# A change to a kernel

A Trainium2 kernel in raw Bass. Each change is traced through the code before it is run; then its result is given, and at the end why.

## The inputs

From the reference program:

~~~python
kernel_name = 'mk_gnn_preln_d4_gnn_r16_a83d61'
~~~

The reference program's inputs, by name, type and shape:

~~~text
x: float32 [3125, 128]
src: int32 [50000]
dst: int32 [50000]
edge_weight: float32 [50000]
L0_gnn_W0: float32 [128, 64]
L0_gnn_b0: float32 [64]
L0_gnn_W1: float32 [128, 64]
L0_gnn_b1: float32 [64]
L0_gnn_fc0: float32 [64, 1]
L0_gnn_bf0: float32 [1]
L0_gnn_fc1: float32 [64, 1]
L0_gnn_bf1: float32 [1]
L1_gnn_W_lin: float32 [128, 128]
L1_gnn_b_lin: float32 [128]
L1_gnn_W_att: float32 [256, 4]
L1_gnn_b_att: float32 [4]
L2_gnn_Wq1: float32 [128, 512]
L2_gnn_bq1: float32 [512]
L2_gnn_Wk1: float32 [128, 512]
L2_gnn_bk1: float32 [512]
L2_gnn_Wv1: float32 [128, 512]
L2_gnn_bv1: float32 [512]
L2_gnn_Ws1: float32 [128, 512]
L2_gnn_bs1: float32 [512]
L2_gnn_Wq2: float32 [512, 256]
L2_gnn_bq2: float32 [256]
L2_gnn_Wk2: float32 [512, 256]
L2_gnn_bk2: float32 [256]
L2_gnn_Wv2: float32 [512, 256]
L2_gnn_bv2: float32 [256]
L2_gnn_Ws2: float32 [512, 128]
L2_gnn_bs2: float32 [128]
L3_gnn_ln_gamma: float32 [128]
L3_gnn_ln_beta: float32 [128]
L3_gnn_W: float32 [128, 256]
L3_gnn_b: float32 [128]
~~~

## The kernel

This version passes the check below. Parts that the changes do not touch are left out, as marked.

~~~python
import concourse.bass as bass
from concourse import mybir
from contextlib import ExitStack
class Steps:
    def __init__(self, eng, sem, i, per, first=0):
        self.eng, self.sem, self.start, self.per, self.n = eng, sem, i * per + first, per, 0
    def did(self, ins):
        self.n += 1
        ins.then_inc(self.sem, 1)
    def link(self, ins):
        self.did(ins)
        self.eng.wait_ge(self.sem, self.start + self.n)
    def end(self):
        assert self.n == self.per, (self.n, self.per)
def gnn_stack(nc, a, out):
    f32, bf16, i32 = mybir.dt.float32, mybir.dt.bfloat16, mybir.dt.int32
    ALU, ACT, AX = mybir.AluOpType, mybir.ActivationFunctionType, mybir.AxisListType.X
    ds = bass.ds
    x_in, src_in, dst_in, w_in = a["x"], a["src"], a["dst"], a["edge_weight"]
    P, F = 128, 128
    N, E = x_in.shape[0], src_in.shape[0]
    NB = -(-N // P)
    NFULL = N // P
    NREST = N - NFULL * P
    NP = NB * P
    J = 400
    HU = 8
# ... lines 28 to 31 left out
    S4 = 4
    U = S4 * HU
    G = -(-(E // P + NB) // U)
    T = G * U
    TQ = T // 4
    TP = T + 1 + (P * J - E) // P
    CB = 5
    CH = NB // CB
    CN = CB * P
    BIG = float(2.0 ** 120)
# ... lines 42 to 52 stand in the diff
    WN = 32
# ... lines 54 to 59 left out
    with ctx:
        def sb(name, shape, dt=f32):
            return ctx.enter_context(nc.sbuf_tensor(name, shape, dt))
        def sem(name):
            return ctx.enter_context(nc.semaphore(name))
        def dram(name, shape, dt=f32):
            return nc.dram_tensor(name, shape, dt, kind="Internal").ap()
        RW = (3, 2)
        rec_dram = [dram("rec_by_src", [P * TP, RW[0]]), dram("rec_by_dst", [P * TP, RW[1]])]
        loT_dram = [dram("loT_src", [J, P], bf16), dram("loT_dst", [J, P], bf16)]
# ... lines 70 to 75 stand in the diff
        t_h2 = dram("t_h2", [NP, F])
# ... lines 77 to 81 left out
        acc = sb("acc", [P, NB, 512])
# ... lines 83 to 86 left out
        alpha = sb("alpha", [P, T, 4])
        ident = sb("ident", [P, P])
        iota_f = sb("iota_f", [P, P])
        pidx = sb("pidx", [P, 1])
# ... lines 91 to 94 left out
        def view(base, at, shape, dt=f32):
# ... lines 96 to 107 left out
        def carve(at, shape, dt=f32):
            return view(work, at, shape, dt)
# ... lines 110 to 112 left out
        ring140 = carve(0, [U, 140])
# ... lines 114 to 118 left out
        l0_small = carve(9920, [6, 32])
        relB = carve(10240, [2, HU * P], bf16)
# ... lines 121 to 133 left out
        assert (NB - 1) * 4 * PER + PER <= STRIP
# ... lines 135 to 145 stand in the diff
        base_lo = carve(10496, [2, HU * 25], bf16)
# ... lines 147 to 169 left out
        relF = bigf[:, t0 + 4 * T:t0 + 5 * T]
# ... lines 171 to 173 left out
        relTs = view(bigf, o1, [4, P], bf16)
        dloTs = view(bigf, o1 + 256, [4, P], bf16)
# ... lines 176 to 198 left out
        node_pos = sb("node_pos", [P, NB], i32)
        deg = [sb("degree_out", [P, NB]), sb("degree_in", [P, NB])]
# ... lines 201 to 215 left out
        XR = 4 * P
# ... lines 217 to 221 left out
        tot = view(accf, 3076, [4, XR])
        pw = view(accf, 5124, [4, XR])
        run = view(accf, 7172, [4, XR])
        keyR = accf[:, 9220:9220 + XR]
# ... lines 226 to 228 left out
        shown = carve(0, [XR, 8])
# ... lines 230 to 232 left out
        hT = carve(1920, [CN])
# ... lines 234 to 239 left out
        ps = ctx.enter_context(nc.psum_tensor("ps", [P, 8, 512], f32))
        psf = ps[:, :, :].rearrange("p a b -> p (a b)")
# ... lines 242 to 244 left out
        records_sum = ps[:, 7, 0:T]
# ... lines 246 to 252 stand in the diff
        tmN = sb("tmN", [P, NB])
        rest = view(accf, 12000, [NB, 4])
# ... lines 255 to 258 left out
        q2 = bigf[:, 0:2 * NP].rearrange("p (b f) -> p b f", f=256)
# ... lines 260 to 266 stand in the diff
        ws2 = carve(9600, [4, 128])
# ... lines 268 to 278 left out
        bv_part = carve(6528, [512], bf16)
# ... lines 280 to 291 left out
        bv4 = view(h2T, 2688, [4, 128])[0:12]
# ... lines 293 to 299 stand in the diff
        qk_b = sb("qk_b", [P, 4])
# ... lines 301 to 304 left out
        bf_b = sb("bf_b", [P, 2])
# ... lines 306 to 308 left out
        s_w0 = sem("weights0_loaded")
        s_pad = sem("pads_set")
        s_filled = sem("rec_dram_filled")
        s_sc = [sem(f"scattered{k}") for k in range(NS)]
        s_cp = sem("scatter_slots_filled")
        s_scd = sem("scatter_order_done")
        s_gate = sem("gate")
        s_rec = sem("rec_back")
        s_relf = sem("rel_compact")
        s_relp = sem("rel_transposed")
        s_rele = sem("rel_evac")
        s_relw = sem("rel_written")
# ... lines 321 to 323 left out
        s_dloB = s_rows[2:4]
        s_gath = [sem(f"gathered{k}") for k in range(S4)]
        s_out = sem("out_written")
        s_wt = sem("weights_loaded")
        s_wT = sem("weights_transposed")
        s_wTe = sem("weights_transposed_copied")
        NWT = 38
# ... lines 331 to 340 left out
        def ph(name):
            if name not in made:
# ... lines 343 to 349 stand in the diff
        RING = {"L1C": 0, "L2A": HALVES, "L2C": 2 * HALVES, "L2D": 3 * HALVES + XH, "L2F": 4 * HALVES + XH}
        CLOSED = {"L0h1": 1, "L0h2": 2, "L1C": 3, "L2F": 4, "L3": 5}
        KEPT = {"v1": 1, "L0h1": 2, "L1C": 3, "L2C": 4}
        SCORED = {"L1": 1, "L2A": 2, "L2D": 3}
        BANKS = [range(b, min(b + 4, NB)) for b in range(0, NB, 4)]
        NBK = len(BANKS)
        TURNED = {"n0": 0, "n1": CH + 1, "n2": CH + NBK + 2, "n3": 2 * CH + NBK + 3, "n4": 3 * CH + NBK + 4}
# ... lines 357 to 368 left out
        SENT = [[NG // NS - (h == NS - 1), GROUPS_BY_DST // NS + (h < GROUPS_BY_DST % NS)] for h in range(NS)]
        VALUES = [sum(SENT[g]) * HU * 16 + CB * 16 for g in range(NS)]
# ... lines 371 to 383 left out
        def half_no(i, h):
            return i * S4 + h
# ... lines 386 to 408 left out
        def loaded_blocks(engine, o, i, h):
            return [b for c in (0, QU) for b in nc.values_load_multi_w_load_instructions(
                blk[o][0:1, ds(i * U + h * HU + c, QU)], engines=[engine], min_val=0, max_val=NB - 1,
                skip_runtime_bounds_check_because="the sort counts block ends and takes the minimum with NB - 1")[1]]
        def tiles_of(i, h):
            return ds(i * U + h * HU, HU)
        def each_half(eng, half):
            with eng.Fori(0, G) as i:
                for h in range(S4):
                    half(i, h)
# ... lines 419 to 424 left out
        def ahead(eng, first, then):
            first(0, 0)
            with eng.Fori(0, G - 1) as i:
                for h in range(S4):
                    first(*((i, h + 1) if h < S4 - 1 else (i + 1, 0)))
                    then(i, h)
            for h in range(S4):
                if h < S4 - 1:
                    first(G - 1, h + 1)
# ... lines 434 to 439 stand in the diff
            for to, edges, loaded in ((kI, src_in, ph("sources_loaded")), (oI, dst_in, s_key), (wF, w_in, s_key)):
                sp.dma_start(to[:, 0:JM], edges[0:P * JM].rearrange("(p j) -> p j", j=JM)).then_inc(loaded, 16)
                sp.dma_start(to[0:EP, JM:JE], edges[P * JM:E].rearrange("(p j) -> p j", j=HU)).then_inc(loaded, 16)
# ... lines 443 to 492 left out
            def records_back(o):
                sp.wait_ge(s_scd, o + 1)
# ... lines 495 to 532 stand in the diff
                sp.wait_ge(ph("node_filled"), FILLED["n2"] + i + 1)
# ... lines 534 to 633 left out
        def _(pool):
# ... lines 635 to 649 left out
            def gate(s, n):
                pool.wait_ge(s, n)
                pool.sem_inc(s_gate, 1)
            def scatter(o):
# ... lines 654 to 668 left out
                def group(i, h, nxt, free):
                    gate(s_cp, (o * (NG - 1) + i * NS + h) * 2 + 2)
                    send(h, range(0, QU))
                    if nxt:
                        slots(*nxt, free)
                    send(h, range(QU, HU))
                last = max(SENT[h][o] for h in range(NS)) - 1
                final = sum(SENT[h][o] > last for h in range(NS))
# ... lines 677 to 683 stand in the diff
                    group(last, h, (last, h + 1) if h < final - 1 else None, True)
# ... lines 685 to 690 stand in the diff
                    pool.sem_inc(ph("ring_free"), S4)
                def slots(i, h, again):
                    if again:
                        pool.wait_ge(s_gath[h], (r * G + i) * HU * 16)
                        pool.sem_inc(s_gate, 1)
                    nc.gpsimd.tensor_copy(idx_slot[:, h * HU:(h + 1) * HU],
                                          rec[o][:, tiles_of(i, h), 0].bitcast(i32)).then_inc(ph("indices"), 1)
                def fetch(h, ks):
                    for k in ks:
                        to = kv_slots(h)[:, k, :] if name == "L2D" else landing[:, h * HU + k, 0:width]
                        nc.gpsimd.indirect_dma_start(
                            to, None, table,
                            bass.IndirectOffsetOnAxis(ap=idx_slot[:, h * HU + k:h * HU + k + 1], axis=0)).then_inc(s_gath[h], 16)
                def half(i, h, nxt, again):
                    gate(ph("indices"), r * G * S4 + half_no(i, h) + 1)
                    if name in RING:
                        gate(ph("ring_free"), RING[name] + half_no(i, h) + 1)
                        if name == "L2A" and not (isinstance(i, int) and i == 0):
                            gate(s_rows[h], copied(i - 1, h))
                        if name == "L2D" and not (isinstance(i, int) and i == 0):
                            gate(s_rows[h], values_copied(i - 1, h))
                        if name == "L2D" and isinstance(i, int) and i == 0 and h >= 2:
                            gate(ph("n2b_evac"), NB + 2 + (h - 1) * HU)
                    elif not (isinstance(i, int) and i == 0):
                        gate(sig(name, "_product"), nth(name, i, h) + 1)
                    fetch(h, range(0, QU))
                    if nxt:
                        slots(*nxt, again)
                    fetch(h, range(QU, HU))
                slots(0, 0, r > 0)
                for stored, n in ready:
                    gate(stored, n)
                for h in range(S4):
                    half(0, h, (0, h + 1) if h < S4 - 1 else (1, 0), r > 0 or h == S4 - 1)
                with pool.Fori(1, G - 1) as i:
                    for h in range(S4):
                        half(i, h, (i, h + 1) if h < S4 - 1 else (i + 1, 0), True)
                for h in range(S4):
                    half(G - 1, h, (G - 1, h + 1) if h < S4 - 1 else None, True)
# ... lines 730 to 736 left out
            for b in range(NB):
                nc.gpsimd.indirect_dma_start(
# ... lines 739 to 745 stand in the diff
            gate(ph("extra_numbers"), 1)
            gate(ph("tile_cols_kept"), 1)
            for to, c in ((picks, 0), (passed, 1)):
                for q in range(4):
                    nc.gpsimd.tensor_scalar(to[0:TQ, q, :], extra_no[0:TQ, :], tile_cols[0:TQ, c, q:q + 1], None, ALU.is_ge).then_inc(ph("extra_numbers"), 1)
# ... lines 751 to 801 left out
        def _(dve):
# ... lines 803 to 805 left out
            def bc(v, n):
                return v.unsqueeze(len(v.shape)).to_broadcast(list(v.shape) + [n])
# ... lines 808 to 1021 left out
                dve.sem_inc(ph("rel_ready"), 1)
# ... lines 1023 to 1027 left out
            dve.sem_inc(ph("node_turned"), 1)
# ... lines 1029 to 1040 left out
            dve.sem_inc(ph("dlo_ready"), 1)
# ... lines 1042 to 1049 stand in the diff
            link(V.tensor_copy(acc[:, :, 64:F], psum_blocks[:, :, 64:F]))
            link(V.tensor_copy(acc[:, :, 128], weights_sum))
            dve.sem_inc(ph("kept"), 1)
            link(V.tensor_copy(acc[:, :, 0:64], psum_blocks[:, :, 0:64]))
            dve.sem_inc(ph("kept"), 1)
# ... lines 1055 to 1067 left out
                dve.sem_inc(ph("l0e_sum"), 1)
# ... lines 1069 to 1080 left out
            def statistics(stage, wait=None):
# ... lines 1082 to 1091 left out
                dve.wait_ge(ph("node_root"), ROOTS["statistics"] + VARS[stage] + 1)
# ... lines 1093 to 1110 stand in the diff
            link(V.tensor_tensor(att_rows[:, 0:4], att_rows[:, 0:4], battb[:, :], ALU.add))
            scores_of = ps[:, 7, 0:NB * 8].rearrange("p (b f) -> p b f", f=8)
            for n, bank in enumerate(BANKS):
                part = slice(bank[0], bank[-1] + 1)
                dve.wait_ge(ph("node_mm"), MM["n1"] + n + 1)
                link(V.tensor_tensor(xl[:, part, :], psum_blocks[:, part, :], rows3[:, 3:4, :].to_broadcast([P, len(bank), F]), ALU.add))
            link(V.tensor_tensor(node1[:, :, 0:4], scores_of[:, :, 0:4],
# ... lines 1118 to 1132 stand in the diff
                return V.tensor_scalar(dst, relB[:, h % 2, :], pidx[:, 0:1], None, ALU.is_equal)
            def scores_first(i, h):
# ... lines 1135 to 1145 stand in the diff
                s = h % 2
# ... lines 1147 to 1162 stand in the diff
                keyI, endI = (accf[:, 3940 + 432 * n:3940 + 432 * n + T].bitcast(i32) for n in range(2))
# ... lines 1164 to 1221 left out
            def softmax(n, H, show):
                R = TQ
                keep, brk, lead, notlead, trail, nottrail = masks(n)
                (CONT, _, A1, B1, AN, BN, CNN, RUN, CR, DR) = (rows[0:H, k, :] for k in range(2, 12))
                dve.sem_inc(ph("sm_scores"), 1)
# ... lines 1227 to 1234 stand in the diff
                mf, ml = ps[0:H, 5, 3 * P:3 * P + R], ps[0:H, 5, 2 * P:2 * P + R]
# ... lines 1236 to 1264 left out
                def merge(h):
                    link(V.scalar_tensor_tensor(tot[0:R, h, :], lead, ps[0:R, 6, h:h + 1], tot[0:R, h, :], ALU.mult, ALU.add))
                    link(V.scalar_tensor_tensor(tot[0:R, h, :], trail, ps[0:R, 6, 8 + h:9 + h], tot[0:R, h, :], ALU.mult, ALU.add))
# ... lines 1268 to 1274 stand in the diff
                    if h:
                        inverse(h - 1)
                inverse(H - 1)
# ... lines 1278 to 1286 stand in the diff
                V.tensor_reduce(v, ps[:, 7, 0:HU * 12].rearrange("p (k c f) -> p k f c", c=3, f=4), AX,
                                ALU.add).then_inc(ph(name + "_read"), 1)
                dve.wait_ge(ph(name + "_read"), half_no(i, h) + 2)
# ... lines 1290 to 1296 left out
            def messages(i, h):
# ... lines 1298 to 1306 left out
                dve.wait_ge(ph("L1C_exp"), half_no(i, h) + 1)
                s.link(V.tensor_tensor(z, pE[:, h % 2, :, 0:4], g[:, :, 136:140], ALU.mult))
                m = g[:, :, 0:F].rearrange("p k (h c) -> p k h c", h=4)
# ... lines 1310 to 1316 stand in the diff
            ahead(dve, messages_first, messages)
            dve.wait_ge(ph("closed"), CLOSED["L1C"])
            link(V.tensor_tensor(x[:, :, :], x[:, :, :], psum_blocks, ALU.add))
            dve.sem_inc(ph("kept"), 1)
            dve.sem_inc(ph("node_turned"), 1)
# ... lines 1322 to 1351 left out
                    V.tensor_tensor(prod[:, k, :].rearrange("p (h c) -> p h c", h=4), q, g, ALU.mult).then_inc(sig("L2A", "_multiplied"), 1)
# ... lines 1353 to 1361 left out
                V.tensor_tensor(alpha[:, tiles_of(i, h), :], aS[:, sl, :], pl, ALU.add).then_inc(sig("L2A", "_scored"), 1)
# ... lines 1363 to 1435 left out
            dve.sem_inc(ph("kept"), 1)
# ... lines 1437 to 1473 left out
                    V.tensor_tensor(q, q, kv_slots(h)[:, k, 0:256], ALU.mult).then_inc(sig("L2D", "_multiplied"), 1)
# ... lines 1475 to 1481 left out
                V.tensor_copy(alpha[:, tiles_of(i, h), 0:2], aS[:, sl, 0:2]).then_inc(sig("L2D", "_scored"), 1)
# ... lines 1483 to 1503 left out
            dve.sem_inc(ph("sums_zero"), 1)
# ... lines 1505 to 1524 left out
            dve.sem_inc(ph("node_turned"), 1)
# ... lines 1526 to 1546 left out
            dve.sem_inc(ph("sums_zero"), 1)
            sweep_one_hots("L3", 1, False)
            dve.wait_ge(ph("closed"), CLOSED["L3"])
            dve.sem_inc(ph("node_turned"), 1)
# ... lines 1551 to 1559 left out
        def _(act):
# ... lines 1561 to 1581 left out
            with act.Fori(0, CH) as i:
# ... lines 1583 to 1586 left out
                A.activation(hT, psf[:, 0:CN], ACT.Copy).then_inc(ph("node_hT"), 1)
                act.wait_ge(ph("node_mm"), MM["n0"] + i + 2)
                act.wait_ge(ph("node_stored"), STORED["n0"] + i + 1)
                A.activation(vs.rearrange("p b f -> p (b f)"), psf[:, 1024:1024 + CN], ACT.Copy).then_inc(ph("n0_evac"), 1)
            act.wait_ge(ph("keyT_written"), 16)
# ... lines 1592 to 1605 stand in the diff
            A.activation(wkT[:, :, 0:F], ps[:, 6, :].rearrange("p (h f) -> p h f", h=4), ACT.Copy)
            A.activation(bq1T[:, :], bq1T[:, :], ACT.Copy, scale=ROOTD)
            A.activation(wlinT, ps[:, 5, 256:384], ACT.Copy)
            A.activation(w3T[:, :, :].rearrange("p a b -> p (a b)"), ps[:, 5, 0:256], ACT.Copy).then_inc(s_wTe, 1)
# ... lines 1610 to 1615 left out
            A.activation(qk_rows[:, 0:3, :].rearrange("p h f -> p (h f)"), ps[:, 5, 0:387], ACT.Copy)
# ... lines 1617 to 1622 stand in the diff
                act.wait_ge(ph("node_stats"), VARS[stage] * 2 + 2)
            def norm(stage, i, to, what, x_):
                for b in range(i * CB, (i + 1) * CB):
                    A.activation(to[:, b, :], x_[:, b, :], what, bias=shift[:, b:b + 1], scale=inv[:, b:b + 1]).then_inc(ph("node_normed"), 1)
# ... lines 1627 to 1639 left out
            def softmax(n, H, show, factor=1.0):
                if n == 1:
                    act.wait_ge(ph("tile_tables"), 2)
                    A.activation(tile_cols[0:TQ, :, :].rearrange("p c q -> p (c q)"), ps[0:TQ, 4, 0:12], ACT.Copy).then_inc(ph("tile_cols_kept"), 1)
                for h in range(H):
                    act.wait_ge(ph("sm_steps"), sm_step(n, "shifted", h))
# ... lines 1646 to 1652 stand in the diff
                        A.activation(alpha[:, :, h].rearrange("p (r q) -> p q r", q=4),
                                     ps[:, h, 0:T].rearrange("p (q r) -> p q r", q=4), ACT.Copy, scale=factor).then_inc(ph("sm_back"), 1)
                        if n == 1:
                            act.wait_ge(ph("sm_returned"), sm_turned_back(n, h, True))
# ... lines 1657 to 1664 stand in the diff
# ... lines 1665 to 1688 left out
            act.sem_inc(sig("L2A", "_scored"), 2)
# ... lines 1690 to 1750 left out
        def _(pe):
# ... lines 1752 to 1817 left out
            def sweep_sums(name, o, width, degrees=False):
                product = sig(name, "_product")
                credit(pe, name, "_product", S4)
                open_sums(7)
                def half(i, h):
                    blocks = loaded_blocks(mybir.EngineType.PE, o, i, h)
                    pe.wait_ge(sig(name, "_onehot"), nth(name, i, h) + 1)
                    pe.wait_ge(s_gath[h], gathered(name, i))
                    for k in range(HU):
                        b = blocks[k]
                        s = h * HU + k
                        if degrees:
                            M.matmul(weights_sum[:, ds(b, 1)], oh[:, s, :], one_column[:, :], start=False, stop=False)
                        ins = M.matmul(psum_blocks[:, ds(b, 1), 0:width], oh[:, s, :], ring[:, h * HU + k, 0:width].unsqueeze(1),
                                       start=False, stop=False)
                    ins.then_inc(product, 1)
                    if PER_HALF.get(name, 0) and not (isinstance(i, int) and i == 0):
                        add_records(name, i, h)
                if name == FIRST_MOVING:
                    pe.sem_inc(ph("records_added"), MOST)
                    M.matmul(records_sum, zero_b[:, 0:P], zero_b[:, 0:T], start=True, stop=False)
                (but_first if PER_HALF.get(name, 0) else each_half)(pe, half)
                if name == "L0h2":
                    M.matmul(records_sum[:, 0:1], zero_b[:, 0:P], zero_b[:, 0:1], start=False, stop=True)
                close_sums(7).then_inc(ph("closed"), 1)
# ... lines 1843 to 1870 left out
            def rel_transpose(v, bank):
                for q in range(4):
# ... lines 1873 to 1901 stand in the diff
                M.transpose(ps[:, 6, h * P:(h + 1) * P], wk1[:, h * P:(h + 1) * P], ident[:, :])
            for h in range(2):
                M.transpose(ps[:, 5, h * P:(h + 1) * P], w3[:, h * P:(h + 1) * P], ident[:, :])
            M.transpose(ps[:, 5, 256:384], wlin[:, :], ident[:, :]).then_inc(s_wT, 1)
# ... lines 1906 to 1912 left out
# ... lines 1913 to 1918 stand in the diff
                    last = M.transpose(psum_blocks[:, b, :], h_all[:, b, :], ident[:, :])
                last.then_inc(ph("node_turned"), 1)
            for n, bank in enumerate(BANKS):
                pe.wait_ge(ph("node_hT"), HT["n1"] + n + 1)
# ... lines 1923 to 1928 left out
            pe.sem_inc(ph("L1_picked"), 2)
# ... lines 1930 to 1949 stand in the diff
                    last = M.transpose(ps[0:TQ, 4, q * P:(q + 1) * P], keyS.rearrange("p (r q) -> p r q", q=4)[:, :, q], ident[:, :])
                last.then_inc(ph("sm_keys_turned"), 1)
                if n == 1:
                    M.matmul(ps[:, 6, 0:T], ident[:, 0:1].to_broadcast([P, P]), keyS, start=True, stop=True).then_inc(ph("tile_tables"), 1)
# ... lines 1954 to 1956 left out
            def softmax(n, H, show):
# ... lines 1958 to 1984 left out
                if not show:
                    for h in range(H):
# ... lines 1987 to 1990 left out
                        if n == 1:
                            if h >= 2:
                                pe.wait_ge(ph("extras_back"), h - 1)
# ... lines 1994 to 2000 stand in the diff
                pe.wait_ge(ph(name + "_read"), half_no(i, h) + 1)
                table = node12[:, :, :, :].rearrange("p b c f -> p b (c f)")
# ... lines 2003 to 2006 left out
            def blocks_of(o, i, h):
# ... lines 2008 to 2014 stand in the diff
# ... lines 2015 to 2018 left out
            def sums_c(i, h):
                m = half_no(i, h)
                blocks = blocks_of(1, i, h)
# ... lines 2022 to 2052 left out
            pe.sem_inc(sig("L2A", "_looked"), 2)
            pe.sem_inc(ph("L2A_summed"), HU)
            pe.sem_inc(sig("L2A", "_multiplied"), HU)
            pe.sem_inc(sig("L2A", "_reduced"), HU)
# ... lines 2057 to 2134 left out
                pe.sem_inc(sig("L2D", "_looked"), 1)
# ... lines 2136 to 2211 left out
~~~

## The check

Each version is built for the chip and then run in the instruction-level simulator with its race detector on. The run must end, and the outputs must be finite and agree with the reference within bounds. A version can fail by a data race, a semaphore race, a deadlock, NaN or inf, wrong values, a read of memory that it has not written, or a refusal by the build. The simulator fills memory that was never written with NaN and refuses most reads of bytes that still belong to an earlier tile. The race detector takes semaphore waits and drains, with what follows from them, as order. Queue order serves between TensorE's matmuls and transposes, except in the row-tile case below; on another engine it does not order a compute instruction's write after an earlier compute instruction's read, whatever the distance. It also counts as data races, when nothing orders them, two engines on one PSUM bank and 32-partition quadrant, reads included; two matmuls from different row tiles of one tiling mode into one bank and quadrant; and two Pool instructions in which different Q7 cores both read or both write the same 16 partitions, the cores being counted from each operand's start partition. A wait on an engine's compute instruction covers its earlier compute instructions. Most reads of SBUF or PSUM bytes last written under another tensor's name are refused, padding included.

## Change 1, to the kernel above

~~~diff
--- before.py
+++ after.py
@@ -42,11 +42,12 @@
     NG = J // HU
     NS = 5
     JQ = J // 4
-    PER_HALF = {"L0h1": 2, "L0h2": 4}
+    PER_HALF = {"L0h1": 1, "L0h2": 3}
     MOST = max(PER_HALF.values())
     MOVED = (G - 1) * 4 * sum(PER_HALF.values())
     MOVED_FROM = {"L0h1": 0, "L0h2": (G - 1) * 4 * PER_HALF["L0h1"]}
     GROUPS_BY_DST = (JE - MOVED) // HU
+    OWN_BEFORE_LAST = 1
     FIRST_MOVING = "L0h1" if PER_HALF["L0h1"] else "L0h2"
     FIRST_MOVED = JE - MOVED
     assert FIRST_MOVED == GROUPS_BY_DST * HU
@@ -70,6 +71,8 @@
         relT_dram = [dram("relT_by_src", [T, P], bf16), dram("relT_by_dst", [T, P], bf16)]
         dloT_dram = dram("dloT_by_src", [T, P], bf16)
         pos_dram = dram("softmax_by_position", [T * P, 8])
+        own_dram = dram("own_scores_by_position", [T * P + 1, 4])
+        t_own = dram("own_scores", [NP, 4])
         t_v0 = dram("t_v0", [NP, F])
         t_v1 = dram("t_v1", [NP, 65])
         t_xl = dram("t_xl", [NP, 140])
@@ -135,11 +138,11 @@
         prod = view(accf, 3076, [HU, 512])
         ohv = carve(8192, [2 * HU, P])
         zero_f = carve(10752, [512], bf16)
-        ohTr = carve(0, [2, HU * P], bf16)
+        own = carve(6528, [512, 4])
         ohTd = carve(2048, [2, HU * P], bf16)
-        dloB = carve(4096, [2, HU * P], bf16)
-        ohhi1 = carve(5120, [2, HU * 26])
-        pick1 = carve(5568, [HU * 104])
+        dloB = relB
+        ohhi1 = carve(5120, [2, HU * NB])
+        pick1 = carve(5568, [HU * 4 * NB])
         looked = sb("looked", [P, 2, HU * 4])
         relw = sb("relw", [P, 2, HU, 5])
         base_hi = carve(10240, [2, HU * 25], bf16)
@@ -246,7 +249,9 @@
         psum_blocks = psf[:, 0:NP].rearrange("p (b f) -> p b f", f=P)
         node1 = sb("node1", [P, NB, 16])
         node12 = sb("node12", [P, NB, 3, 4], bf16)
-        node11 = sb("node11", [P, NB, 3, 4], bf16)
+        by_block12 = sb("by_block12", [P, 3, 4, NB], bf16)
+        own_pos = sb("own_pos", [P, NB], i32)
+        first_key = sb("first_key", [P, 1], i32)
         sums = sb("sums", [P, NB, 4])
         tile_no = sb("tile_no", [P, 4])
         tile_cols = sb("tile_cols", [P, 3, 4])
@@ -260,7 +265,7 @@
         s2 = bigf[:, 2 * NP:3 * NP].rearrange("p (b f) -> p b f", f=F)
         kv = [bigf[:, at:at + CB * 512].rearrange("p (b f) -> p b f", f=512) for at in (3 * NP, 2 * NP)]
         hT_all = accf[:, NP:2 * NP]
-        wlinT = carve(5120, [P])
+        wlinT = carve(10752, [P])
         OVERWRITTEN = 2 * HU
         flT = carve(5120, [2, CN], bf16)
         wkv2 = carve(7552, [4, 512])
@@ -293,7 +298,7 @@
         bv12 = sb("bv12", [12, 4, 128], bf16)
         third = sb("third", [12, 4])
         w3 = h2T[:, 1440:1696]
-        wqT = carve(4608, [4, P])
+        wqT = carve(10240, [4, P])
         wkT = view(h2T, 1696, [4, 129])
         qk_w = wq1
         wq2 = [view(wq1, 0, [2, 256]), view(qk_rows[:, :, :].rearrange("p h f -> p (h f)"), 0, [2, 256])]
@@ -343,7 +348,7 @@
                 made[name] = sem(name)
             return made[name]
         rounds = {n: r for r, n in enumerate(("L0h1", "L0h2", "L1C", "L2A", "L2D", "L3"))}
-        rel_rounds = {n: r for r, n in enumerate(("L1", "L1C", "L2A", "L2D"))}
+        rel_rounds = {n: r for r, n in enumerate(("L1C", "L2A", "L2D"))}
         EARLIER = {"L0h2": 1, "L3": 2, "L2D": 1}
         SHARED = {"L0h1": "sum", "L0h2": "sum", "L3": "sum", "L2A": "dot", "L2D": "dot"}
         HALVES = G * S4
@@ -434,6 +439,8 @@
                 then(G - 1, h)
         def bases_of(i, s):
             return before_tile[:, :, ds(i * 2 * HU + s * HU, HU)].rearrange("p b k -> p k b")
+        def found_scores(s):
+            return psf[:, s * 1024:(s + 1) * 1024].rearrange("p (k z) -> p k z", z=P)
         @block.sync
         def _(sp):
             sp.wait_ge(s_pad, 1)
@@ -495,38 +502,49 @@
                 sp.dma_start(rec[o][:, :, :].rearrange("p t w -> p (t w)"),
                              rec_dram[o].rearrange("(p t) w -> p (t w)", p=P)[:, 0:T * RW[o]]).then_inc(s_rec, 16)
             def rel_rows_out(o):
-                sp.wait_ge(s_rele, 2 if o == 0 else 3)
-                sp.dma_start(relT_dram[o].rearrange("(q r) e -> r q e", q=4), relTs[0:TQ, :, :]).then_inc(s_relw, 16)
-                if o == 0:
-                    sp.dma_start(dloT_dram.rearrange("(q r) e -> r q e", q=4), dloTs[0:TQ, :, :]).then_inc(s_relw, 16)
+                sp.wait_ge(s_rele, o + 1)
+                to, rows_T = (relT_dram[1], relTs) if o else (dloT_dram, dloTs)
+                sp.dma_start(to.rearrange("(q r) e -> r q e", q=4), rows_T[0:TQ, :, :]).then_inc(s_relw, 16)
             def rel_rows(name, o):
                 used = ph("rel_used")
-                if name == "L1":
-                    sp.sem_inc(used, 2)
+                sp.sem_inc(used, 2)
                 with sp.Fori(0, G) as i:
                     for h in range(S4):
                         sp.wait_ge(used, rel_rounds[name] * G * S4 + half_no(i, h) + 1)
                         rows_h = relT_dram[o][tiles_of(i, h), :].rearrange("t e -> (t e)")
                         sp.dma_start(relB[:, h % 2, :], rows_h.partition_broadcast(P)).then_inc(s_relB[h % 2], 16)
-                        if name == "L1":
-                            dlo_h = dloT_dram[tiles_of(i, h), :].rearrange("t e -> (t e)")
-                            sp.dma_start(dloB[:, h % 2, :], dlo_h.partition_broadcast(P)).then_inc(s_dloB[h % 2], 16)
+            def target_rows(i, h, used):
+                if used:
+                    sp.wait_ge(ph("L1_onehot"), half_no(i, h) - 1)
+                dlo_h = dloT_dram[tiles_of(i, h), :].rearrange("t e -> (t e)")
+                sp.dma_start(dloB[:, h % 2, :], dlo_h.partition_broadcast(P)).then_inc(s_dloB[h % 2], 16)
             records_back(0)
             rel_rows_out(0)
             sp.wait_ge(ph("kept"), KEPT["v1"])
             sp.dma_start(t_v1.rearrange("(b p) f -> p b f", p=P), acc[:, :, 64:129]).then_inc(ph("v1_table"), 16)
+            sp.dma_start(own_dram[0:T * P, :].rearrange("(p a x) f -> p a (x f)", p=P, a=T // 32),
+                         acc[:, 0:T // 32, 384:512]).then_inc(ph("own_filled"), 16)
+            sp.wait_ge(s_relw, 16)
+            for h in (0, 1):
+                target_rows(0, h, False)
             sp.wait_ge(ph("n1_done"), 1)
+            sp.dma_start(t_own.rearrange("(b p) f -> p b f", p=P), node1[:, :, 0:4]).then_inc(ph("xl_table"), 16)
             sp.dma_start(t_xl.rearrange("(b p) f -> p b f", p=P)[:, :, 0:F], xl).then_inc(ph("xl_table"), 16)
-            sp.wait_ge(s_relw, 32)
-            rel_rows("L1", 0)
+            for h in (2, 3):
+                target_rows(0, h, True)
+            with sp.Fori(1, G) as i:
+                for h in range(S4):
+                    target_rows(i, h, True)
+            sp.wait_ge(ph("own_sent"), 16 * NB)
+            sp.dma_start(own[0:TQ, 1:XR, :], own_dram[0:T * P, :].rearrange("(r x) f -> r x f", x=XR)[:, 1:XR, :]).then_inc(ph("own_back"), 16)
             records_back(1)
             sp.wait_ge(ph("scored"), SCORED["L1"])
             sp.dma_start(pos_dram.rearrange("(r x) f -> r (x f)", x=XR), shown[0:TQ, :, :].rearrange("p x f -> p (x f)")).then_inc(ph("pos_written"), 16)
             rel_rows_out(1)
             for g in range(NS):
-                sp.wait_ge(s_sc[g], VALUES[g])
+                sp.wait_ge(ph("sums_inverted"), g + 1)
                 sp.dma_start(table_rows(t_xl, g)[:, :, F:F + 12], node1[:, g * CB:(g + 1) * CB, 0:12]).then_inc(ph("xl_table"), 16)
-            sp.wait_ge(s_relw, 48)
+            sp.wait_ge(s_relw, 32)
             rel_rows("L1C", 1)
             sp.wait_ge(ph("kept"), KEPT["L1C"])
             for i in range(CH):
@@ -677,7 +695,14 @@
                 slots(0, 0, o == 1)
                 for h in range(NS):
                     group(0, h, (0, h + 1) if h < NS - 1 else (1, 0), o == 1 or h == NS - 1)
-                with pool.Fori(1, last) as i:
+                ahead_of_own = max(last - OWN_BEFORE_LAST, 1) if o else last
+                if ahead_of_own > 1:
+                    with pool.Fori(1, ahead_of_own) as i:
+                        for h in range(NS):
+                            group(i, h, (i, h + 1) if h < NS - 1 else (i + 1, 0), True)
+                if o == 1:
+                    own_rows()
+                for i in range(ahead_of_own, last):
                     for h in range(NS):
                         group(i, h, (i, h + 1) if h < NS - 1 else (i + 1, 0), True)
                 for h in range(final):
@@ -685,6 +710,18 @@
                 for h in range(NS):
                     gate(s_sc[h], sum(SENT[h][0:o + 1]) * HU * 16)
                 pool.sem_inc(s_scd, 1)
+            def own_rows():
+                gate(ph("own_filled"), 16)
+                gate(ph("n1_done"), 1)
+                for b in range(NB):
+                    nc.gpsimd.indirect_dma_start(
+                        own_dram, bass.IndirectOffsetOnAxis(ap=own_pos[:, b:b + 1], axis=0),
+                        node1[:, b, 0:4], None).then_inc(ph("own_sent"), 16)
+                gate(ph("xl_table"), 32)
+                gate(ph("n1_done"), 2)
+                nc.gpsimd.indirect_dma_start(
+                    own[:, 0, :], None, t_own,
+                    bass.IndirectOffsetOnAxis(ap=first_key[:, 0:1], axis=0)).then_inc(ph("own_back"), 16)
             def gathers(name, o, table, width, landing, *ready):
                 r = rounds[name]
                 if name in RING and RING[name] == 0:
@@ -739,7 +776,7 @@
                     node1[:, b, 4:12], None, pos_dram,
                     bass.IndirectOffsetOnAxis(ap=node_pos[:, b:b + 1], axis=0)).then_inc(s_sc[b // CB], 16)
             gate(ph("rel_ready"), 2)
-            gathers("L1C", 1, t_xl, 140, ring140, (ph("xl_table"), 16 + 16 * NS))
+            gathers("L1C", 1, t_xl, 140, ring140, (ph("xl_table"), 32 + 16 * NS))
             gathers("L2A", 1, t_h2, F, ring, (ph("node_rows"), ROWS["n2"] + 16 * CH))
             gate(ph("sm_turned"), 5)
             nc.gpsimd.iota(extra_no, [[1, NX]], base=0, channel_multiplier=0, allow_small_or_imprecise_dtypes=True).then_inc(ph("extra_numbers"), 1)
@@ -1042,8 +1079,25 @@
             link(V.tensor_single_scalar(dI, rec[0][:, :, 0].bitcast(i32), 7, ALU.arith_shift_right))
             link(V.tensor_copy(dhiF, dI))
             dve.wait_ge(ph("node_rows"), ROWS["n0"] + 16 * CH)
-            dve.wait_ge(s_rele, 2)
+            dve.wait_ge(s_rele, 1)
             V.memset(zero_b, 0.0).then_inc(ph("sums_zero"), 1)
+            dve.wait_ge(s_wt, NWT * 16)
+            for n in range(3):
+                link(V.tensor_reduce(third[:, n:n + 1], ident[0:12, 4 * n:4 * n + 4], AX, ALU.add))
+            bv_all, bv_now, bv_out = bv4[:, :, :].rearrange("p h f -> p (h f)"), bv_part[0:12, :], bv12[:, :, :].rearrange("p h f -> p (h f)")
+            for n in range(3):
+                link(V.tensor_copy(bv_now, bv_all))
+                if n < 2:
+                    link(V.tensor_tensor(bv_all, bv_all, bv_now, ALU.subtract))
+                if n == 0:
+                    link(V.tensor_scalar(bv_out, bv_now, third[:, 0:1], None, ALU.mult))
+                else:
+                    link(V.scalar_tensor_tensor(bv_out, bv_now, third[:, n:n + 1], bv_out, ALU.mult, ALU.add))
+            link(V.memset(acc[:, 0:T // 32, 384:512], 0.0))
+            link(V.tensor_copy(l0_small[:, 4, 0:NB], node_pos[:, :]))
+            link(V.tensor_scalar(l0_small[:, 5, 0:NB], deg[0][:, :], 0.0, float(T * P), ALU.is_equal, ALU.mult))
+            link(V.tensor_tensor(own_pos[:, :], l0_small[:, 4, 0:NB], l0_small[:, 5, 0:NB], ALU.max))
+            link(V.memset(first_key[:, :], 0.0))
             moved_edges()
             sweep_one_hots("L0h1", 0, True)
             dve.wait_ge(ph("closed"), CLOSED["L0h1"])
@@ -1093,18 +1147,6 @@
                 link(V.reciprocal(inv, dev))
                 link(V.scalar_tensor_tensor(shift, mean_var[:, :, 0], -1.0, inv, ALU.mult, ALU.mult))
                 dve.sem_inc(ph("node_stats"), 1)
-            dve.wait_ge(s_wt, NWT * 16)
-            for n in range(3):
-                link(V.tensor_reduce(third[:, n:n + 1], ident[0:12, 4 * n:4 * n + 4], AX, ALU.add))
-            bv_all, bv_now, bv_out = bv4[:, :, :].rearrange("p h f -> p (h f)"), bv_part[0:12, :], bv12[:, :, :].rearrange("p h f -> p (h f)")
-            for n in range(3):
-                link(V.tensor_copy(bv_now, bv_all))
-                if n < 2:
-                    link(V.tensor_tensor(bv_all, bv_all, bv_now, ALU.subtract))
-                if n == 0:
-                    link(V.tensor_scalar(bv_out, bv_now, third[:, 0:1], None, ALU.mult))
-                else:
-                    link(V.scalar_tensor_tensor(bv_out, bv_now, third[:, n:n + 1], bv_out, ALU.mult, ALU.add))
             dve.sem_inc(ph("node_turned"), 1)
             statistics("n1")
             dve.wait_ge(s_wTe, 2)
@@ -1118,15 +1160,13 @@
                                  att_rows[:, 0:4].unsqueeze(1).to_broadcast([P, NB, 4]), ALU.add))
             link(V.tensor_tensor(node1[:, :, 12:16], scores_of[:, :, 4:8],
                                  att_rows[:, 4:8].unsqueeze(1).to_broadcast([P, NB, 4]), ALU.add))
-            link(V.memset(ohhi1, 1.0))
             def split(lk_, parts, value):
                 for n in range(3):
                     lk_(V.tensor_copy(parts[n], value))
                     if n < 2:
                         lk_(V.tensor_tensor(value, value, parts[n], ALU.subtract))
-            for table, values in ((node12, node1[:, :, 12:16]), (node11, node1[:, :, 0:4])):
-                link(V.tensor_copy(rest, values))
-                split(link, [table[:, :, c, :] for c in range(3)], rest)
+            link(V.tensor_copy(rest, node1[:, :, 12:16]))
+            split(link, [by_block12[:, c, :, :].rearrange("p f b -> p b f") for c in range(3)], rest)
             dve.sem_inc(ph("n1_done"), 1)
             def rel_one_hots(name, i, h, dst):
                 dve.wait_ge(s_relB[h % 2], rel_count(name, i, h))
@@ -1135,11 +1175,8 @@
                 s = h % 2
                 dve.wait_ge(s_dloB[s], (i * 2 + h // 2 + 1) * 16)
                 dve.wait_ge(ph("L1_found"), half_no(i, h) + 1)
-                V.tensor_scalar(ohTd[:, s, :], dloB[:, s, :], pidx[:, 0:1], None, ALU.is_equal)
-                rel_one_hots("L1", i, h, ohTr[:, s, :]).then_inc(ph("L1_onehot"), 1)
-                dve.wait_ge(ph("L1_onehot"), half_no(i, h) + 1)
-                dve.sem_inc(ph("rel_used"), 1)
-                hi = ohhi1[:, s, :].rearrange("p (k b) -> p k b", b=26)[:, :, 0:NB]
+                V.tensor_scalar(ohTd[:, s, :], dloB[:, s, :], pidx[:, 0:1], None, ALU.is_equal).then_inc(ph("L1_onehot"), 1)
+                hi = ohhi1[:, s, :].rearrange("p (k b) -> p k b", b=NB)
                 V.tensor_tensor(hi, bc(dhiF[:, tiles_of(i, h)], NB),
                                 bval[:, 0:NB].unsqueeze(1).to_broadcast([P, HU, NB]), ALU.is_equal).then_inc(ph("L1_high"), 1)
             def scores_then(i, h):
@@ -1147,16 +1184,14 @@
                 m = half_no(i, h)
                 dve.wait_ge(ph("L1_high"), m + 1)
                 dve.wait_ge(ph("L1_found"), m + 3)
-                two = pick1.rearrange("p (c z f) -> p c z f", c=2, f=4)
-                hi = ohhi1[:, s, :].rearrange("p (c z) -> p c z", c=2)
-                V.tensor_tensor(two, ps[:, 2 * s:2 * s + 2, 0:416].rearrange("p c (z f) -> p c z f", f=4),
-                                bc(hi, 4), ALU.mult).then_inc(ph("L1_picked"), 1)
+                hi = ohhi1[:, s, :].rearrange("p (k b) -> p k b", b=NB)
+                V.tensor_tensor(pick1.rearrange("p (k f b) -> p k f b", f=4, b=NB),
+                                found_scores(s)[:, :, 0:4 * NB].rearrange("p k (f b) -> p k f b", f=4),
+                                hi.unsqueeze(2).to_broadcast([P, HU, 4, NB]), ALU.mult).then_inc(ph("L1_picked"), 1)
                 dve.wait_ge(ph("L1_picked"), m + 3)
-                V.tensor_reduce(alpha[:, tiles_of(i, h), :], pick1.rearrange("p (k b f) -> p k f b", b=26, f=4), AX,
+                V.tensor_reduce(alpha[:, tiles_of(i, h), :], pick1.rearrange("p (k f b) -> p k f b", f=4, b=NB), AX,
                                 ALU.add).then_inc(ph("L1_scored"), 1)
                 dve.wait_ge(ph("L1_scored"), m + 1)
-            ahead(dve, scores_first, scores_then)
-            link(V.scalar_tensor_tensor(alpha[:, :, :], alpha[:, :, :], 0.2, alpha[:, :, :], ALU.mult, ALU.max))
             def windows_of_tiles():
                 first_key = ps[:, 6, 0:T]
                 gap, last = accf[:, 3076:3076 + T], accf[:, 3508:3508 + T]
@@ -1227,8 +1262,15 @@
                 back = slice(None, None, -1)
                 def spread(h):
                     link(V.tensor_tensor_scan(tot[0:R, h, back], brk[:, 1:XR + 1][:, back], run[0:R, h, back], -BIG, ALU.add, ALU.max))
+                if n == 0:
+                    dve.wait_ge(ph("own_back"), 32)
                 for h in range(H):
+                    if n == 0:
+                        link(V.tensor_tensor_scan(pw[0:R, h, :], keep[:, 0:XR], own[0:R, :, h], 0.0, ALU.mult, ALU.add))
                     dve.wait_ge(ph("sm_turned"), (0, 4, 8)[n] + h + 1)
+                    if n == 0:
+                        link(V.tensor_tensor(pw[0:R, h, :], ps[0:R, h, :], pw[0:R, h, :], ALU.add))
+                        link(V.scalar_tensor_tensor(ps[0:R, h, :], pw[0:R, h, :], 0.2, pw[0:R, h, :], ALU.mult, ALU.max))
                     link(V.tensor_tensor_scan(run[0:R, h, :], brk[:, 0:XR], ps[0:R, h, :], -BIG, ALU.add, ALU.max))
                     spread(h)
                 dve.sem_inc(ph("sm_rows"), 1)
@@ -1268,7 +1310,8 @@
                     dve.sem_inc(ph("sm_steps"), 1)
                 def inverse(h):
                     dve.wait_ge(ph("sm_made"), sm_made(n, "safe", h))
-                    link(V.reciprocal(shown[0:R, :, 4 + h] if show else tot[0:R, h, :], tot[0:R, h, :]))
+                    if not show:
+                        link(V.reciprocal(tot[0:R, h, :], tot[0:R, h, :]))
                     dve.sem_inc(ph("sm_steps"), 1)
                 for h in range(H):
                     merge(h)
@@ -1278,9 +1321,17 @@
                 if n == 1:
                     window_tables()
             softmax_keys(0, 0, 4)
+            link(V.tensor_scalar(first_key[0:TQ, :], keyR[0:TQ, 0:1], 0.0, None, ALU.max))
+            dve.sem_inc(ph("n1_done"), 1)
+            ahead(dve, scores_first, scores_then)
             softmax(0, 4, True)
             dve.sem_inc(ph("scored"), 1)
+            link(V.tensor_copy(node12[:, :, :, :].rearrange("p b c f -> p c f b"), by_block12[:, :, :, :]))
             records(1)
+            for g in range(NS):
+                dve.wait_ge(s_sc[g], VALUES[g])
+                sums_of = node1[:, g * CB:(g + 1) * CB, 8:12]
+                V.reciprocal(sums_of, sums_of).then_inc(ph("sums_inverted"), 1)
             def looked_up(name, i, h):
                 v = looked[:, h % 2, :].rearrange("p (k f) -> p k f", f=4)
                 dve.wait_ge(sig(name, "_looked"), half_no(i, h) + 3)
@@ -1310,7 +1361,7 @@
                 s.link(V.tensor_tensor(m, m, bc(z, 32), ALU.mult))
             link(V.memset(zero_b, 0.0))
             dve.sem_inc(ph("sums_zero"), 1)
-            dve.wait_ge(ph("xl_table"), 16 + 16 * NS)
+            dve.wait_ge(ph("xl_table"), 32 + 16 * NS)
             link(V.tensor_scalar(tmN[:, :], deg[1][:, :], 0.0, None, ALU.is_equal))
             link(V.tensor_tensor(xl, xl, bc(tmN[:, :], F), ALU.mult))
             link(V.tensor_tensor(x[:, :, :], x[:, :, :], xl, ALU.add))
@@ -1592,14 +1643,7 @@
             keep_counts(1)
             high_bases(1)
             act.wait_ge(s_relp, 1)
-            A.activation(relTs[0:TQ, :, :].rearrange("p q e -> p (q e)"), ps[0:TQ, 7, :], ACT.Copy).then_inc(s_rele, 1)
-            act.wait_ge(s_relp, 2)
             A.activation(dloTs[0:TQ, :, :].rearrange("p q e -> p (q e)"), ps[0:TQ, 6, :], ACT.Copy).then_inc(s_rele, 1)
-            act.wait_ge(s_w0, 128)
-            for hop in (0, 1):
-                act.wait_ge(ph("l0e_sum"), hop + 1)
-                A.activation(l0_small[:, 4, 0:NB], l0_small[:, 3, 0:NB], ACT.Sigmoid,
-                             bias=bf_b[:, hop:hop + 1]).then_inc(ph("l0e_gate"), 1)
             act.wait_ge(s_wt, NWT * 16)
             act.wait_ge(s_wT, 1)
             A.activation(wqT[:, :, :].rearrange("p h f -> p (h f)"), ps[:, 7, :], ACT.Copy, scale=ROOTD)
@@ -1617,6 +1661,11 @@
             A.activation(watt[:, :], ps[:, 6, 258:266], ACT.Copy)
             A.activation(att_rows[:, :], ps[:, 6, 266:274], ACT.Copy)
             A.activation(qk_rows[:, 3, :], ps[:, 6, 129:258], ACT.Copy).then_inc(s_wTe, 1)
+            act.wait_ge(s_w0, 128)
+            for hop in (0, 1):
+                act.wait_ge(ph("l0e_sum"), hop + 1)
+                A.activation(l0_small[:, 4, 0:NB], l0_small[:, 3, 0:NB], ACT.Sigmoid,
+                             bias=bf_b[:, hop:hop + 1]).then_inc(ph("l0e_gate"), 1)
             def root(stage):
                 act.wait_ge(ph("node_stats"), VARS[stage] * 2 + 1)
                 A.activation(dev, dev, ACT.Sqrt).then_inc(ph("node_root"), 1)
@@ -1646,7 +1695,7 @@
                     A.activation(pw[0:TQ, h, :], pw[0:TQ, h, :], ACT.Exp).then_inc(ph("sm_made"), 1)
                 for h in range(H):
                     act.wait_ge(ph("sm_steps"), sm_step(n, "merged", h))
-                    A.activation(tot[0:TQ, h, :], tot[0:TQ, h, :], ACT.Copy, bias=1e-16).then_inc(ph("sm_made"), 1)
+                    A.activation(shown[0:TQ, :, 4 + h] if show else tot[0:TQ, h, :], tot[0:TQ, h, :], ACT.Copy, bias=1e-16).then_inc(ph("sm_made"), 1)
                 if not show:
                     for h in range(H):
                         act.wait_ge(ph("sm_returned"), sm_turned_back(n, h))
@@ -1657,8 +1706,7 @@
                             A.activation(alpha_x[:, :, h], ps[:, 5 + 2 * (h % 2), 0:NX], ACT.Copy).then_inc(ph("extras_back"), 1)
             softmax_keys(0, 4)
             softmax(0, 4, True)
-            act.wait_ge(s_relp, 3)
-            act.wait_ge(s_relw, 32)
+            act.wait_ge(s_relp, 2)
             A.activation(relTs[0:TQ, :, :].rearrange("p q e -> p (q e)"), ps[0:TQ, 7, :], ACT.Copy).then_inc(s_rele, 1)
             def exp_l1c(i, h):
                 act.wait_ge(ph("L1C_dve"), half_no(i, h) * 5 + 3)
@@ -1873,29 +1921,10 @@
                     last = M.transpose(ps[0:TQ, bank, q * P:(q + 1) * P], v[:, q * TQ:(q + 1) * TQ], ident[:, :])
                 last.then_inc(s_relp, 1)
             pe.wait_ge(ph("map_kept"), 2)
-            pe.wait_ge(ph("rel_ready"), 1)
-            rel_transpose(relF, 7)
             pe.wait_ge(ph("dlo_ready"), 1)
             rel_transpose(dloF, 6)
-            pe.wait_ge(s_rele, 2)
-            pe.wait_ge(ph("sums_zero"), 1)
-            sweep_sums("L0h1", 0, F, True)
-            pe.wait_ge(ph("kept"), KEPT["L0h1"])
-            sweep_sums("L0h2", 0, 65)
-            def by_block(weights, turned=hT):
-                for b in range(CB):
-                    last = M.matmul(psf[:, 1024 + b * P:1024 + (b + 1) * P], turned[:, b * P:(b + 1) * P], weights,
-                                    start=True, stop=True)
-                return last
-            def by_nodes(at, pairs, flags_turned=0):
-                for c, w in ((0, 512), (512, CN - 512)):
-                    for n, (wt, mv) in enumerate(pairs):
-                        if flags_turned and c == 0 and n == 2:
-                            pe.wait_ge(ph("n2b_flT"), flags_turned)
-                        last = M.matmul(psf[:, at + c:at + c + w], wt, mv(c, w), start=n == 0, stop=n == len(pairs) - 1)
-                return last
+            pe.wait_ge(s_rele, 1)
             pe.wait_ge(s_wt, NWT * 16)
-            pe.wait_ge(ph("node_turned"), TURNED["n1"] + 1)
             for h in range(4):
                 M.transpose(ps[:, 7, h * P:(h + 1) * P], wq1[:, h * P:(h + 1) * P], ident[:, :])
             for h in range(4):
@@ -1913,6 +1942,23 @@
             M.matmul(ps[:, 6, 258:266], wlinT, watt[:, :], start=True, stop=True)
             M.matmul(ps[:, 6, 266:274], blinT[:, 0:1].to_broadcast([P, P]), watt[:, :], start=True, stop=True).then_inc(s_wT, 1)
             pe.wait_ge(s_wTe, 2)
+            pe.wait_ge(ph("sums_zero"), 1)
+            sweep_sums("L0h1", 0, F, True)
+            pe.wait_ge(ph("kept"), KEPT["L0h1"])
+            sweep_sums("L0h2", 0, 65)
+            def by_block(weights, turned=hT):
+                for b in range(CB):
+                    last = M.matmul(psf[:, 1024 + b * P:1024 + (b + 1) * P], turned[:, b * P:(b + 1) * P], weights,
+                                    start=True, stop=True)
+                return last
+            def by_nodes(at, pairs, flags_turned=0):
+                for c, w in ((0, 512), (512, CN - 512)):
+                    for n, (wt, mv) in enumerate(pairs):
+                        if flags_turned and c == 0 and n == 2:
+                            pe.wait_ge(ph("n2b_flT"), flags_turned)
+                        last = M.matmul(psf[:, at + c:at + c + w], wt, mv(c, w), start=n == 0, stop=n == len(pairs) - 1)
+                return last
+            pe.wait_ge(ph("node_turned"), TURNED["n1"] + 1)
             for bank in BANKS:
                 pe.wait_ge(ph("node_normed"), NORMED["n1"] + bank[-1] + 1)
                 for b in bank:
@@ -1930,20 +1976,13 @@
             def score(i, h):
                 s = h % 2
                 m = half_no(i, h)
-                blocks = loaded_blocks(mybir.EngineType.PE, 0, i, h)
                 pe.wait_ge(ph("L1_onehot"), m + 1)
                 pe.wait_ge(ph("L1_picked"), m + 1)
                 for k in range(HU):
-                    bank, at = 2 * s + k // 4, (k % 4) * 104
                     for c in range(3):
-                        M.matmul(ps[:, bank, at:at + 100].rearrange("p (b f) -> p b f", f=4), ohTd[:, s, k * P:(k + 1) * P],
-                                 node12[:, :, c, :], start=c == 0, stop=c == 2)
-                    for c in range(3):
-                        last = M.matmul(ps[:, bank, at + 100:at + 104].rearrange("p (b c f) -> p b c f", b=1, c=1), ohTr[:, s, k * P:(k + 1) * P],
-                                        node11[:, ds(blocks[k], 1), c:c + 1, :], start=c == 0, stop=c == 2)
+                        last = M.matmul(found_scores(s)[:, k, 0:4 * NB], ohTd[:, s, k * P:(k + 1) * P],
+                                        by_block12[:, c, :, :].rearrange("p f b -> p (f b)"), start=c == 0, stop=c == 2)
                 last.then_inc(ph("L1_found"), 1)
-            pe.wait_ge(ph("n1_done"), 1)
-            each_half(pe, score)
             def softmax_keys(n, H):
                 pe.wait_ge(ph("sm_keys"), n + 1)
                 for q in range(4):
@@ -1994,7 +2033,9 @@
                             for q in range(4):
                                 last = M.matmul(ps[:, 5 + 2 * (h % 2), 0:NX], pw[0:TQ, h, q * P:(q + 1) * P], picks[0:TQ, q, :], start=q == 0, stop=q == 3)
                             last.then_inc(ph("sm_returned"), 1)
+            pe.wait_ge(ph("n1_done"), 1)
             softmax_keys(0, 4)
+            each_half(pe, score)
             softmax(0, 4, True)
             def look_up(name, i, h, blocks, one_hots):
                 pe.wait_ge(ph("rel_used"), rel_rounds[name] * G * S4 + half_no(i, h) + 3)
@@ -2008,7 +2049,7 @@
                 return loaded_blocks(mybir.EngineType.PE, o, i, h)
             pe.wait_ge(ph("rel_ready"), 2)
             rel_transpose(relF, 7)
-            pe.wait_ge(s_rele, 3)
+            pe.wait_ge(s_rele, 2)
             pe.wait_ge(ph("sums_zero"), 2)
             for what in ("_product", "_looked"):
                 pe.sem_inc(ph("L1C" + what), 2)
~~~

### Trace

1. The diff, hunk by hunk.
 - Constants: `PER_HALF` becomes 1 and 3, and `OWN_BEFORE_LAST` is new.
 - DRAM: `own_dram` [T*P+1, 4] and `t_own` are new.
 - Carves: `ohTr` goes, `own` is at 6528, `dloB = relB`, and `ohhi1`/`pick1` are NB wide.
 - Tables: `by_block12`, `own_pos` and `first_key` replace `node11`. `wlinT` moves to 10752 and `wqT` to 10240.
 - `rel_rounds` loses L1, and `found_scores` is new (PSUM banks 0-3).
 - SP: relT goes out for order 1 only, plus an `own_filled` DMA, `target_rows`, `t_own` and `own_back`. `xl_table` counts rise by 16.
 - Pool: `scatter` is split around `own_rows`.
 - DVE: the weight split moves before L0h1, with a memset of `acc[:, 0:T // 32, 384:512]`. L1 scores shrink, the own scan enters softmax, and `sums_inverted` is new.
 - ACT: one rel evacuation goes, the hop gates move, and `shown` 4+h is written here.
 - PE: weight products move before L0h1, and `score` follows `softmax_keys`.

2. Sizes. `base_hi` has HU*25, so NB = 25 if that 25 is NB; then NP = 3200, CH = 5 and CN = 640. With J = 400 and E near 50000, G = 13, T = 416, TQ = 104 and XR = 512. TQ*XR = 53248 = T*P, so `own_dram[0:T*P]` fits the `(r x)` split. The fill is p=128, a=13, x=32; x*f = 128 matches columns 384:512. Shapes agree.

3. Does the new `PER_HALF` keep the group count whole? MOVED = 12*4*4 = 192. With JE = 392, 200 remain, which is 25 groups, and each of the five SENT[h][1] is 5. In order 1, `last` = 4 and `ahead_of_own` = max(3, 1) = 3. `Fori(1, 3)` runs i = 1, 2, the Python loop runs i = 3, and `final` = 5 covers i = 4. The handoffs (3,0) and (4,0) line up. In order 0, `ahead_of_own` equals `last`, so the added loop is empty. The counts close.

4. Can `own_rows` deadlock? It waits for `own_filled`, `n1_done` 1, `xl_table` 32 and `n1_done` 2. DVE increments the second `n1_done` after `softmax_keys(0, 0, 4)`, before `ahead`. PE runs `softmax_keys(0, 4)` after `n1_done` 1 and before `score`. SP gives `xl_table` 32 after `n1_done` 1. SP's `target_rows` waits only for `L1_onehot`, which needs scores and not Pool. SP then waits for `own_sent` 16*NB, fed after `n1_done` 1. No cycle appears in these lines.

5. PSUM in `score`: `found_scores(s)` gives eight 128-column slots in banks 2s and 2s+1, of which 100 columns are used. Each c-chain finishes before the next `start`, so the clearing of bits that the Trainium skill's PSUM page describes (the whole bank on a first matmul) harms no open group. DVE reads one parity after `L1_found` m+3 while PE is held from that parity by `L1_picked`. The key transposes use bank 4. The added `pw` sum takes one PSUM input, which VectorE permits.

6. `own`, a carve of `work`, is written in full on the rows read: column 0 by the gather and 1:XR by SP, 16 each, and DVE waits for `own_back` 32. `first_key` is memset on all partitions and then set on 0:TQ. `own` spans 6528-8576 and `pick1` ends at 6368. The overlap with `ohv` (8192 up) belongs to stage L2F, after the last read of `own`. In the scan, a segment head has keep 0 and takes its own score, and later positions carry it, provided `node_pos` names the head; that line is left out. Closed as far as printed.

7. `shown[..., 4+h]` is now ACT's. The `sm_made` count is unchanged, DVE waits for it in `inverse`, and then increments `scored`, so SP's read is ordered. Reciprocals move to node1 8:12 after `VALUES[g]`, and `sums_inverted` gates SP's send. These close.

8. `wqT` and `wlinT` now lie inside `relB`. Their reads end before PE's `s_wTe` 2 wait, ahead of L0h1. `dloB` is first filled after `kept` 1, at the end of L0h1. Whether the left-out lines still use `base_hi`/`base_lo` then is not shown.

9. The `own_filled` DMA: `acc[:, 0:T // 32, 384:512]` is its source. For block b the flat columns are 512b+384 to 512b+512, with b = 0..12. The memset is linked and comes before `kept`, so the source is ready. Who must not write these bytes until the DMA has read them? `hT_all = accf[:, NP:2 * NP]` is columns 3200-6400 of the same buffer. Block 6 gives 3456-3584, block 7 gives 3968-4096, and so on to block 11, 6016-6144: six slices inside `hT_all`.

10. When is `hT_all` written? Stage n1 turns nodes bank by bank: PE waits for `HT["n1"] + n + 1` for each of the NBK banks, where the other printed stage uses the CN-wide `hT`. A whole-NP turned buffer fits n1; the ACT lines that write it are left out. Those writes precede the n1 matmuls, hence `n1_done` 1.

11. Does any wait put the fill DMA's completion before them? Its semaphore, `own_filled`, is a new name and has one waiter, `gate(ph("own_filled"), 16)` in `own_rows`. The next line there waits for `n1_done` 1, and no n1 work depends on Pool passing the gate. `own_back` comes later still. The preceding `v1_table` DMA has its own semaphore, and the Trainium skill's DMA page states that only the completion semaphore orders, not the queue. SP's next DMAs wait for `s_relw` and `n1_done`, not for the fill. So the DMA read of blocks 6-11 and the n1 write of `hT_all` are unordered, however early the DMA runs in practice.

12. Softmax's `tot` and `pw` (3076-7172) also overlap these slices, but their first writes follow DVE's `own_back` wait, which is downstream of Pool's `own_filled` gate. That part closes.

13. Forecast: counts, PSUM and the deadlock paths hold. The fault expected first is the read by the zero-fill DMA against stage n1's write into the same columns of `acc`, with no wait between them. The remaining doubt is that the n1 write itself is among the left-out lines.

Verdict before the run: it fails with a data race (chance of passing: 36 in 100).

### Result

The version failed with a data race.

~~~text
RaceCondition: Single-core race (core 0)
WRITE(acc) without proper synchronization with prior op READ(acc) that updates own_filled to 16, but this WRITE only waited on own_filled >= 0. The prior op is SDMA packets on HWDGE queue of SP (qSPDynamicHW) engines 0,1,2,3,4,5,6,7,8,9,10,11,12,13,14,15 (#166 on engine 0).
Prior Instruction I-203 :  SP DMACopy out=[dt.float32@own_scores_by_position_set:[[128, 1664], [1, 1], [1, 128]]] in=[dt.float32@acc_set+384:[[12800, 128], [512, 13], [1, 128]]] queue=qSPDynamicHW mode=Copy oob_is_err=True cce_op=AluOpType.bypass single_packet=False ant_dge_precooked=False  update:S[own_filled]+=16
Current Instruction I-12930 : ACT Activation out=[dt.float32@acc_set+384:[[12800, 128], [1, 128]]] in=[dt.float32@x_nodes_set+384:[[3200, 128], [1, 128]], dt.float32@acc_set+9891:[[12800, 128], [1, 1]], dt.float32@acc_set+9859:[[12800, 128], [1, 1]], 0] func=ActivationFunctionType.Relu  update:S[node_normed]++1
~~~

## Trying a fix

Steps 9 to 11 find the missing wait but expect the write in `hT_all`. I-203 is the `own_filled` fill, reading `acc` from 384 in 13 blocks. I-12930 is ACT's Relu norm of `x_nodes` block 3 into columns 384 to 512 of `acc`, the first dense block to meet the source. It counts `node_normed` and knows only `own_filled >= 0`. The added fill reads bytes that stage n1 reuses. DVE must wait for 16 before `statistics("n1")`: every norm waits for `node_stats`, and later n1 writes follow it. The change also makes the credit of 2 on `rel_used` unconditional. If left-out lines also call `rel_rows` for L2A and L2D, each call would add 2, loosening the waits of SP and `look_up`; only L1C, now first, should give it.

~~~diff
--- before.py
+++ after.py
@@ -508,5 +508,6 @@
             def rel_rows(name, o):
                 used = ph("rel_used")
-                sp.sem_inc(used, 2)
+                if name == "L1C":
+                    sp.sem_inc(used, 2)
                 with sp.Fori(0, G) as i:
                     for h in range(S4):
@@ -1149,4 +1150,5 @@
                 dve.sem_inc(ph("node_stats"), 1)
             dve.sem_inc(ph("node_turned"), 1)
+            dve.wait_ge(ph("own_filled"), 16)
             statistics("n1")
             dve.wait_ge(s_wTe, 2)
~~~

`own_filled` reaches 16 only when all the fill has landed, and DVE's later `node_stats` increments carry that to ACT. No deadlock follows: SP issues the fill after the first `kept`, which DVE gave before L0h2. The `rel_used` credit is one pair in all. The remaining risk is a hidden fault later, such as `softmax_keys` now running before the scores with its masks in left-out carves, or `own_pos` relying on left-out positions. Chance of passing: 66 in 100.

The patched version stopped with an error in the simulator.

~~~text
RuntimeError: Attempt to update semaphore #147 own_back but it's being used by a software dma
~~~

### A second try, on top of the first

The `acc` race is gone, and a second fault that it hid now shows. The message names semaphore #147, `own_back`, as already in use by a software DMA when another update comes. The change gives that name to two kinds of DMA: Pool's gather of `own[:, 0, :]` from `t_own` adds 16 with descriptors made by software, and SP's load of `own[0:TQ, 1:XR, :]` adds 16 from a hardware queue. DVE waits for the sum, 32. The simulator refuses a semaphore shared so. Each side needs a semaphore of its own, and DVE must wait for 16 on both. The other new names stay on one side: `own_filled` and both added `xl_table` counts come from SP, `own_sent` from Pool. Giving Pool's single gather the new name leaves SP's load untouched.

~~~diff
--- before.py
+++ after.py
@@ -723,5 +723,5 @@
                 nc.gpsimd.indirect_dma_start(
                     own[:, 0, :], None, t_own,
-                    bass.IndirectOffsetOnAxis(ap=first_key[:, 0:1], axis=0)).then_inc(ph("own_back"), 16)
+                    bass.IndirectOffsetOnAxis(ap=first_key[:, 0:1], axis=0)).then_inc(ph("own_heads"), 16)
             def gathers(name, o, table, width, landing, *ready):
                 r = rounds[name]
@@ -1266,5 +1266,6 @@
                     link(V.tensor_tensor_scan(tot[0:R, h, back], brk[:, 1:XR + 1][:, back], run[0:R, h, back], -BIG, ALU.add, ALU.max))
                 if n == 0:
-                    dve.wait_ge(ph("own_back"), 32)
+                    dve.wait_ge(ph("own_back"), 16)
+                    dve.wait_ge(ph("own_heads"), 16)
                 for h in range(H):
                     if n == 0:
~~~

`own_back` is then raised by SP alone and `own_heads` by Pool alone, each to 16, and the two waits cover the same bytes as the old 32, so the refusal goes and no order is lost. One more semaphore is taken, which should fit after #147. The run had reached the own-score loads, so the softmax, the reciprocals in `node1` and the later rounds are still untested; a hidden race or wrong values there is the remaining risk. Chance of passing: 68 in 100.

The patched version passed the check.

The run confirms the two DMA mends together; it was not made on a chip. The first patch cures the race: the fill's read now precedes the n1 writes. The second only meets the simulator's refusal: the old wait for 32 counted the same two DMAs in full, and nothing printed shows a fault of a chip there. The second try speaks of two added `xl_table` counts; the change adds one, for `t_own`, and SP raises it. It gives up running DVE's `statistics("n1")` beside the fill; a wait on ACT before the norm would also serve. The `rel_used` hunk rests on a guess at left-out calls. That fault is unproven.

## Why change 1 failed

The rule that decides the race is the message's; the Trainium skill's DMA page likewise gives the completion semaphore as the only order. The fill that reads these columns of `acc` at this point is new with the change; the `t_v1` store before it reads columns 64 to 129 of each block. A chip has the same missing order: a late read would put normalised values in place of zeros into `own_dram`. With the L0h2 sweep between, corruption there is possible, not certain; not run.

The second rule is the simulator's: a semaphore in use by a software DMA takes no update from another kind.

The trace in hindsight. The forecast was right, by step 11: no wait puts the fill's completion before the n1 writes. Step 10 rested on left-out lines and took `hT_all` as the overwriting buffer; the write reported starts at column 384, outside 3200-6400. Step 9's "six slices inside `hT_all`" is right for blocks 6 to 11, but the reported clash is with the fill's block 0. Step 6, "16 each, and DVE waits for `own_back` 32", gives the count correctly but did not ask whether a gather from Pool and a load from SP may share one semaphore; the second run showed that they may not. Step 2's doubt, "if that 25 is NB", is settled by the message: a row of 12800 in `acc` gives NB = 25, and 1664 rows of 128 in `own_dram` give T = 416. Steps 6 and 8 left doubts on `node_pos` and the carves; the patched version leaves both as they are and passes.

To carry over. When a change adds a DMA that reads a shared scratch buffer, list every later writer of those columns through each view of it, and follow the DMA's completion semaphore to each writer's engine. For the simulator, check also that no semaphore in use by Pool's software DMAs is raised by SP's hardware ones.
